# A change to a kernel

A Trainium2 kernel in raw Bass. Each change is traced through the code before it is run; then its result is given, and at the end why.

## The kernel

This version passes the check below. Parts that the changes do not touch are left out, as marked.

~~~python
from contextlib import ExitStack
import concourse.bass as bass
from concourse import mybir
F32 = mybir.dt.float32
F32R = mybir.dt.float32r
BF16 = mybir.dt.bfloat16
ALU = mybir.AluOpType
ACT = mybir.ActivationFunctionType
X_AXIS = mybir.AxisListType.X
P = 128
D = 256
KC = D // P
BATCH, SEQ = 2, 512
TOKENS = BATCH * SEQ
NT = TOKENS // P
QT = SEQ // P
EPS = 1e-5
HEADS0, DH0 = 16, 128
GROUP = 4
GROUPS = HEADS0 // GROUP
# ... lines 21 to 25 left out
HEADS1, DH1 = 16, 16
HM = P // DH1
# ... lines 28 to 30 left out
def program(nc, a):
    with ExitStack() as ctx:
# ... lines 33 to 36 left out
        bank = [ctx.enter_context(nc.psum_tensor(f"bank{i}", [P, 512], F32)) for i in range(8)]
        X = sb("X", [P, NT, D], F32)
        xnT_hi = sb("xnT_hi", [P, KC, TOKENS], F32R)
        xnT_lo = sb("xnT_lo", [P, KC, TOKENS], F32R)
# ... lines 41 to 43 left out
        FWORDS, RWORDS = 18944, 26624
# ... lines 45 to 63 left out
        def f(v):
            return v.bitcast(F32)
        stats = small[:, 0:48].rearrange("p (t s) -> p t s", t=NT)
# ... lines 67 to 69 left out
        s_x = [sem(f"s_x{i}") for i in range(2)]
        s_const = sem("s_const")
# ... lines 72 to 82 stand in the diff
            dve.wait_ge(s_aggr, NT * (n + 1))
            nc.vector.tensor_scalar(std, mean_var[:, :, 1], EPS, None, ALU.add).then_inc(s_eps, 1)
# ... lines 85 to 87 left out
            for t in range(NT):
                nc.vector.tensor_scalar(xn[:, t, :], X[:, t, :], mean_var[:, t, 0:1], rstd[:, t:t + 1],
                                        ALU.subtract, ALU.mult).then_inc(s_xn, 1)
            for r in range(4):
# ... lines 92 to 98 stand in the diff
            act.wait_ge(s_eps, n + 1)
            nc.scalar.activation(std, std, ACT.Sqrt).then_inc(s_std, 1)
# ... lines 101 to 118 stand in the diff
                   k_scaled=(KC * P,), prob=(4, TRI))
        wqk_raw, wv_raw, wo_raw = A["wqk_raw"], A["wv_raw"], A["wo_raw"]
        k_scaled, prob = A["k_scaled"], A["prob"]
        R = layout(rarena, RWORDS, wqk_hi=(GROUP, 2, KC, P), wqk_lo=(GROUP, 2, KC, P),
                   wv_hi=(KC, GROUP * P), wv_lo=(KC, GROUP * P), wo_hi=(GROUP, D), wo_lo=(GROUP, D),
                   qk_hi=(2, 2, SEQ), qk_lo=(2, 2, SEQ), v_hi=(BATCH, QT, GROUP * P), v_lo=(BATCH, QT, GROUP * P),
                   pT_hi=(2, SEQ), pT_lo=(2, SEQ), zT_hi=(GROUP, SEQ), zT_lo=(GROUP, SEQ))
        wqk_hi, wqk_lo, wv_hi, wv_lo, wo_hi, wo_lo = (R[n] for n in ("wqk_hi", "wqk_lo", "wv_hi", "wv_lo", "wo_hi", "wo_lo"))
        qk_hi, qk_lo, v_hi, v_lo = (R[n] for n in ("qk_hi", "qk_lo", "v_hi", "v_lo"))
# ... lines 128 to 155 left out
        def job_number(u, kind, i=0):
            return next(n for n, j in enumerate(JOBS) if (j[0], j[1], j[2]) == (u, kind, i))
        def last_value_job(b):
            return job_number(GROUP * b + 2, "v", QT - 1)
        def slot_jobs(u, step):
            return [(n, kind, i) for n, (uu, kind, i, s) in enumerate(JOBS) if uu == u and s == step]
        def back(g, u, k):
# ... lines 163 to 169 stand in the diff
                return gg, uu, UNITS * gg + uu
            def value_product(k, kt):
                gg, uu, v = unit(k)
                b, h = uu // GROUP, uu % GROUP
                pe.wait_ge(s_pT_lo, QT * v + kt + 1)
# ... lines 175 to 183 left out
                nc.tensor.matmul(out, v_lo[:, b, kt, hs], pT_hi[:, n, 0:w], start=False,
                                 stop=(kt == QT - 1)).then_inc(s_pv, 1)
            def output_product(gg, b, pair):
# ... lines 187 to 191 left out
                for t in range(2):
                    i = 2 * pair + t
                    ts = slice(i * P, (i + 1) * P)
                    for h in range(GROUP):
                        out = y_bank[:, t * D:(t + 1) * D]
                        nc.tensor.matmul(out, zT_hi[:, h, ts], wo_hi[:, h, :], start=(h == 0), stop=False)
                        nc.tensor.matmul(out, zT_hi[:, h, ts], wo_lo[:, h, :], start=False, stop=False)
# ... lines 199 to 205 stand in the diff
                    if not (first and u == TURNED and i < 2):
# ... lines 207 to 228 left out
                if has[0]:
                    for n, kind, j in slot_jobs(u, i):
# ... lines 231 to 245 left out
                        for m, (lhs, rhs) in enumerate(terms):
# ... lines 247 to 249 left out
                    value_product(TURNED, i - 1)
# ... lines 251 to 262 stand in the diff
                    if not (first and u == TURNED and i < 2):
                        act.wait_ge(s_pv, QT * v + i - 1)
                    w = SEQ - i * P
                    nc.scalar.activation(pT_hi[:, i % 2, 0:w], pT_bank[i % 2][:, 0:w], ACT.Identity).then_inc(s_pT_hi, 1)
                if has[SCORED]:
                    gg, uu, v = unit(SCORED)
                    act.wait_ge(s_max, QT * v + i + 1)
                    if not first or u >= 5:
                        act.wait_ge(s_pT, QT * (v - 3))
                    w = (i + 1) * P
                    nc.scalar.activation(prob[:, uu % 4, tri(i):tri(i) + w], score_bank[i % 2][:, 0:w], ACT.Exp,
                                         bias=neg_max[:, i:i + 1],
                                         accum_out=row_sum[:, uu % 2, i:i + 1]).then_inc(s_exp, 1)
                if i == 0 and has[FINISHED]:
                    gg, uu, v = unit(FINISHED)
                    act.wait_ge(s_pv, QT * (v + 1))
                    if not first or uu >= GROUP:
                        act.wait_ge(s_y, 2 * (BATCH * gg + uu // GROUP))
                    nc.scalar.activation(zT_hi[:, uu % GROUP, :], z_bank[:, :], ACT.Identity,
                                         bias=bias_now[:, uu, 2:3]).then_inc(s_z_hi, 1)
                if has[0]:
                    for n, kind, j in slot_jobs(u, i):
                        act.wait_ge(s_proj, NJ * g + n + 1)
                        b, h = u // GROUP, u % GROUP
                        out, bias = job_target(u, kind, j, qk_hi, v_hi), 0.0
                        if kind == "v":
                            if not first:
                                act.wait_ge(s_pv, QT * (UNITS * g - (GROUP if b == 0 else 0)))
                        else:
                            if not first or u >= 2:
                                act.wait_ge(s_score, QT * (UNITS * g + u - 1))
                            act.wait_ge(s_bias, UNITS * g + u + 1)
                            bias = bias_now[:, u, 0:1] if kind == "q" else bias_now[:, u, 1:2]
# ... lines 296 to 302 stand in the diff
                return gg, uu, UNITS * gg + uu
# ... lines 304 to 310 stand in the diff
                    if not (first and u == SCORED):
# ... lines 312 to 314 left out
                if has[TURNED]:
# ... lines 316 to 318 left out
                    nc.vector.tensor_tensor(pT_lo[:, i % 2, 0:w], pT_bank[i % 2][:, 0:w], f(pT_hi[:, i % 2, 0:w]),
                                            ALU.subtract).then_inc(s_pT_lo, 1)
                if i == 0 and has[FINISHED]:
                    gg, uu, v = unit(FINISHED)
                    dve.wait_ge(s_z_hi, v + 1)
                    nc.vector.scalar_tensor_tensor(
                        out=zT_lo[:, uu % GROUP, :], in0=z_bank[:, :],
                        scalar=bias_now[:, uu, 2:3],
                        in1=f(zT_hi[:, uu % GROUP, :]), op0=ALU.add, op1=ALU.subtract).then_inc(s_z_lo, 1)
# ... lines 328 to 333 left out
                if has[0]:
                    for n, kind, j in slot_jobs(u, i):
# ... lines 336 to 338 left out
                        if kind == "v":
                            nc.vector.tensor_tensor(lo, proj_bank[n % 2][:, :], f(hi), ALU.subtract).then_inc(s_proj_lo, 1)
# ... lines 341 to 357 left out
        def one(n):
            return scale0[:, 1:2].broadcast_to((P, n))
# ... lines 360 to 388 left out
        def normalise(pool, g, u, first=False):
# ... lines 390 to 396 left out
        def attn_pool_early(pool, g, first=False):
# ... lines 398 to 437 left out
        def attn_loads(sp, g, first=False):
# ... lines 439 to 454 left out
        RING = 4
# ... lines 456 to 459 left out
        QK_R, V_R, O_R = 2 * GROUP * 2 * KC * P, 2 * KC * GROUP * P, 2 * GROUP * D
        M0 = layout(rarena, QK_R, expert=(RING, 2 * HID), pick=(RING, P), lat_hi=(TOKENS,), lat_lo=(TOKENS,))
# ... lines 462 to 470 left out
        s_gate0, s_value0 = sem("s_gate0"), sem("s_value0")
# ... lines 472 to 477 left out
        s_zeros, s_acc, s_out0, s_out0_added = (sem(n) for n in ("s_zeros", "s_acc", "s_out0", "s_out0_added"))
# ... lines 479 to 486 left out
        def expert_loads(sp, e, par, first=False):
# ... lines 488 to 508 left out
        def expert_hi(pool, e, par, first=False):
# ... lines 510 to 519 left out
            nc.vector.tensor_scalar(M0["pick"][0:2 * E0, par, :],
                                    B0["pick"][0:2 * E0, bass.ds(e, 1), :].rearrange("p o n -> p (o n)"),
                                    1.0, None, ALU.mult).then_inc(s_pick, 1)
# ... lines 523 to 530 left out
        def front(pe, n, j):
            x, par = j % 2, j // 2
            half = slice(x * SEQ, (x + 1) * SEQ)
# ... lines 534 to 537 left out
            nc.tensor.matmul(bank[4 + x][:, :], M0["pick"][0:2 * E0, par, :], M0["wT"][0:2 * E0, half],
                             start=True, stop=True).then_inc(s_front, 1)
# ... lines 540 to 546 left out
        def mix0_logits():
            nc.tensor.wait_ge(s_m0_w, 1)
            nc.tensor.wait_ge(s_proj_lo, NJ * GROUPS)
# ... lines 550 to 557 left out
        def mix0_latent(x):
# ... lines 559 to 562 left out
            half = slice(x * SEQ, (x + 1) * SEQ)
            k = 0
            for ws, xs in (("down_hi", xnT_hi), ("down_hi", xnT_lo), ("down_lo", xnT_hi)):
                for c in range(KC):
                    mm = nc.tensor.matmul(bank[5 - x][:, :], M0[ws][:, c, :], xs[:, c, half],
# ... lines 568 to 586 stand in the diff
            for t in range(NT):
                mm = nc.tensor.transpose(bank[2 + t // 4][0:2 * E0, (t % 4) * P:(t % 4 + 1) * P],
                                         f(M0["w_split"][:, t, :]), ident[:, :])
                if t % 4 == 3:
                    mm.then_inc(s_wT_ps, 1)
        def mix0_tensor(pe):
            def block_of(k, first=False, last=False):
                for j in range(BLOCK):
# ... lines 595 to 597 left out
                    if not (first and j < 2):
# ... lines 599 to 604 stand in the diff
                            nc.tensor.matmul(bank[6 + x][0:LAT, :], zeros_bf[:, 0:LAT], zeros_bf[:, LAT:LAT + SEQ],
# ... lines 606 to 636 left out
        def mix0_sigmoid():
            nc.scalar.wait_ge(s_logit0, 1)
            nc.scalar.activation(B0["e"].rearrange("p t e -> p (t e)"), bank[4][:, 0:NT * E0], ACT.Exp,
                                 scale=-1.0).then_inc(s_e0, 1)
# ... lines 641 to 644 left out
        def mix0_shared_relu(x):
            nc.scalar.wait_ge(s_gate0, x + 1)
            nc.scalar.activation(N0["shared_gate"][:, x, :], bank[x][:, :], ACT.Relu).then_inc(s_relu, 1)
# ... lines 648 to 670 left out
        def mix0_choose(dve):
            e, p, b, left, top = (B0[n] for n in ("e", "p", "b", "left", "top"))
            dve.wait_ge(s_m0_raw, 16 * N_M0)
            dve.wait_ge(s_e0, 1)
            route0(dve, nc.vector.tensor_scalar(e, e, 1.0, None, ALU.add))
            route0(dve, nc.vector.reciprocal(p, e))
            route0(dve, nc.vector.tensor_tensor(b, p, B0["route_bias"].rearrange("p (o e) -> p o e", o=1)
                                                .broadcast_to((P, NT, E0)), ALU.add))
            for t in range(NT):
                nc.vector.max(top[:, t, :], b[:, t, :]).then_inc(s_route0, 1)
            route0_steps[0] += NT
            dve.wait_ge(s_route0, route0_steps[0])
            for t in range(NT):
                nc.vector.match_replace(left[:, t, :], top[:, t, :], b[:, t, :], -3.0e38).then_inc(s_route0, 1)
            route0_steps[0] += NT
# ... lines 686 to 699 left out
        def mix0_latent_lo(x):
            nc.vector.wait_ge(s_lat_hi, x + 1)
            half = slice(x * SEQ, (x + 1) * SEQ)
            nc.vector.tensor_tensor(M0["lat_lo"][:, half], bank[5 - x][:, :], f(M0["lat_hi"][:, half]),
                                    ALU.subtract).then_inc(s_lat_lo, 1)
        def mix0_shared_prod(x):
            nc.vector.wait_ge(s_relu, x + 1)
            nc.vector.wait_ge(s_value0, x + 1)
            nc.vector.tensor_tensor(N0["shared_prod"][:, x, :], bank[5 - x][:, :], N0["shared_gate"][:, x, :],
                                    ALU.mult).then_inc(s_prod, 1)
        def mix0_vector(dve):
# ... lines 711 to 713 left out
            def block_of(k, first=False, last=False):
                for j in range(BLOCK):
                    n = BLOCK * k + j
                    dve.wait_ge(s_relu, n + 3)
                    dve.wait_ge(s_value0, n + 3)
                    if not (first and j < RING):
                        dve.wait_ge(s_hid, n - 1)
                    nc.vector.tensor_tensor(G0["prod"][:, j % RING, :], bank[2 + j % 2][:, :], G0["gate"][:, j % RING, :],
                                            ALU.mult).then_inc(s_prod, 1)
# ... lines 723 to 729 left out
                    dve.wait_ge(s_front, n + 1)
# ... lines 731 to 742 stand in the diff
            for e in range(2):
                expert_hi(pool, e, e, first=True)
            for x in range(2):
                pool.wait_ge(s_prod, x + 1)
                nc.gpsimd.tensor_tensor(N0["shared_hid"][:, x * SEQ:(x + 1) * SEQ], N0["shared_prod"][:, x, :],
                                        N0["shared_gate"][:, x, :], ALU.mult).then_inc(s_hid, 1)
            def block_of(k, first=False, last=False):
                for j in range(BLOCK):
# ... lines 751 to 756 left out
                    nc.gpsimd.tensor_tensor(B0["hid"][:, j % RING, :], G0["prod"][:, j % RING, :],
                                            G0["gate"][:, j % RING, :], ALU.mult).then_inc(s_hid, 1)
            mix0_blocks(pool, block_of)
        M0_END = QK_R + V_R
        STEPS = BATCH * KC
        TILES = HM * QT
        L1a = layout(farena, FWORDS, rope=(4, SEQ), w_raw=(3, KC, D), cos=(SEQ,), sin=(SEQ,), blocks=(HM, DH1 + 1),
                     gate=(HEADS1,), w_out=(KC, D), rot=(2, KC, SEQ), low=(KC, SEQ), k_feat=(KC, SEQ),
                     memory=(STEPS, HM, DH1 + 1), q_feat=(STEPS, SEQ), k_rows=(NT, D),
                     values=(STEPS, QT, HM, DH1 + 1), attended=(STEPS, QT, HM, DH1 + 1))
        L1b = layout(farena, FWORDS, prob=(2, SEQ), head_values=(HM, QT, VW), z=(SEQ,), skip=(1024 + 552 + 1136,),
                     pT=(2, QT, SEQ))
        L1c = layout(farena, FWORDS, skip=(2048 + 1536 + 1024 + 136 + 16 + 512,), mixed=(KC, TOKENS), out=(2, 2, D),
                     inv=(2, 2, HEADS1), gates=(2, HEADS1))
# ... lines 771 to 781 stand in the diff
        neg_max1 = small[:, 112:116]
        N_L1 = 5
        C = DH1 + 1
        def l1_loads(sp):
            sp.wait_ge(s_hid, 2)
            sp.wait_ge(s_pT, QT * UNITS * GROUPS)
            for dst, name in ((L1a["w_raw"], "l1_w"), (L1a["cos"], "l1_cos"), (L1a["sin"], "l1_sin"),
                              (L1a["blocks"], "l1_blocks")):
                sp.dma_start(dst, a[name]).then_inc(s_l1_raw, 16)
            sp.dma_start(L1a["gate"], a["l1_gate"].broadcast_to((P, HEADS1))).then_inc(s_l1_raw, 16)
            sp.dma_start(L1a["w_out"], a["l1_w_out"]).then_inc(s_l1_out_raw, 16)
        def l1_pick_load(sp):
# ... lines 794 to 799 stand in the diff
            for w in range(3):
                flat = "p c d -> p (c d)"
                raw, hi, lo = (v[:, w, :, :].rearrange(flat) for v in (L1a["w_raw"], R1["w_hi"], R1["w_lo"]))
# ... lines 803 to 825 stand in the diff
                terms = [(l, r) for l, r in ((left[0], right[0]), (left[0], right[1]), (left[1], right[0]))]
                k = 0
                for l, r in terms:
                    for c in range(KC):
                        mm = nc.tensor.matmul(out, l(c), r(c), start=(k == 0), stop=(k == 2 * KC + 1))
# ... lines 831 to 935 stand in the diff
            if (first and n < lag) or (tail and lag <= n):
# ... lines 937 to 952 left out
            nc.tensor.matmul(out, R1["pick"][:, pr, 2 * w, :], R1["qk_hi"][:, w, bass.ds(s, 1), :]
                             .rearrange("p o t -> p (o t)"), start=True, stop=False)
            nc.tensor.matmul(out, R1["pick"][:, pr, 2 * w + 1, :], R1["qk_lo"][:, w, bass.ds(s, 1), :]
                             .rearrange("p o t -> p (o t)"), start=False, stop=True).then_inc(s_sel_k if w else s_sel_q, 1)
        def l1_tensor_slot(pe, s, n, first=False, tail=False):
# ... lines 958 to 983 left out
            if at:
                ss, t = at
                h, kt = t // QT, t % QT
# ... lines 987 to 1003 left out
        def l1_scalar_slot(act, s, n, first=False, tail=False):
# ... lines 1005 to 1040 left out
        def l1_vector_slot(dve, s, n, first=False, tail=False):
# ... lines 1042 to 1129 left out
        def mix_vector(dve):
            done = [0]
# ... lines 1132 to 1142 left out
            for t in range(NT):
# ... lines 1144 to 1154 left out
                for w, src in ((0, mem), (1, att)):
                    scale = inv[:, w, :].rearrange("p (m h o) -> p m h o", m=KC, o=1).broadcast_to((P, KC, HM, DH1))
# ... lines 1157 to 1186 left out
        def chunk_load(sp, k, c, first=False):
# ... lines 1188 to 1201 left out
        def split_chunk(pool, k, c, used, first=False):
# ... lines 1203 to 1238 left out
        def mix1_tensor(pe):
# ... lines 1240 to 1251 left out
            def projection(out, k, x):
                half = slice(x * SEQ, (x + 1) * SEQ)
# ... lines 1254 to 1275 left out
                nc.tensor.matmul(bank[2][:, :], M1["pick"][0:2 * E1, :], M1["wT"][0:2 * E1, x * SEQ:(x + 1) * SEQ],
                                 start=True, stop=True).then_inc(s_ex1, 1)
# ... lines 1278 to 1313 left out
        def mix1_scalar(act):
# ... lines 1315 to 1325 left out
            nc.scalar.activation(D1["w"], D1["w"], ACT.Exp).then_inc(s_exd1, 1)
            silu(0, 0, first=True)
            for x in range(2):
                act.wait_ge(s_wT1_ps, x + 1)
                nc.scalar.activation(M1["wT"][0:2 * E1, x * SEQ:(x + 1) * SEQ], bank[2 + x][0:2 * E1, :],
                                     ACT.Identity).then_inc(s_wT1, 1)
# ... lines 1332 to 1338 left out
        def mix1_vector(dve):
            done = [0]
            def step(ins):
                done[0] += 1
                ins.then_inc(s_route1, 1)
                dve.wait_ge(s_route1, done[0])
# ... lines 1345 to 1353 left out
                step(nc.vector.max(found[:, t, :], logit[:, t, 0:E1]))
# ... lines 1355 to 1361 stand in the diff
            step(nc.vector.tensor_tensor(w, w, left[:, :, 0:E1], ALU.mult))
            step(nc.vector.tensor_reduce(total, w, X_AXIS, ALU.add))
            step(nc.vector.reciprocal(total, total))
            step(nc.vector.tensor_tensor(w, w, wide(total.rearrange("p (t o) -> p t o", o=1)), ALU.mult))
            nc.vector.tensor_copy(M1["w_split"][:, :, 0:E1], w).then_inc(s_split1, 1)
            dve.wait_ge(s_split1, 1)
            nc.vector.tensor_tensor(M1["w_split"][:, :, E1:2 * E1], w, f(M1["w_split"][:, :, 0:E1]),
                                    ALU.subtract).then_inc(s_split1, 1)
            def pick(c):
                nc.vector.tensor_scalar(M1["pick"][0:2 * E1, :],
                                        B1["pick"][0:2 * E1, bass.ds(c, 1), :].rearrange("p o n -> p (o n)"),
                                        1.0, None, ALU.mult).then_inc(s_pick2, 1)
            def hidden(n, x, first=False):
# ... lines 1375 to 1378 left out
                nc.vector.tensor_tensor(D1["prod"][:, x, :], bank[1][:, :], D1["silu"][:, x, :], ALU.mult).then_inc(s_prod1, 1)
# ... lines 1380 to 1383 left out
                nc.vector.tensor_tensor(D1["hid"][:, x, :], bank[2][:, :], D1["prod"][:, x, :], ALU.mult).then_inc(s_hid1, 1)
# ... lines 1385 to 1403 left out
        def _(sp):
            for i in range(2):
                sp.dma_start(X[:, 4 * i:4 * i + 4, :], a["x"][:, 4 * i:4 * i + 4, :]).then_inc(s_x[i], 16)
            for dst, name in consts:
                sp.dma_start(dst[:], a[name]).then_inc(s_const, 16)
            sp.dma_start(bo_row[:], a["b_o"].broadcast_to((P, D))).then_inc(s_const, 16)
# ... lines 1410 to 1421 left out
            for r in range(4):
                sp.wait_ge(s_y1[r], 1)
                sp.dma_start(a["out"][:, 2 * r:2 * r + 2, :], X[:, 2 * r:2 * r + 2, :]).then_inc(s_out, 16)
            sp.wait_ge(s_out, 64)
        @block.tensor
        def _(pe):
            norm_tensor(pe, 0)
            pe.wait_ge(s_xnl, 4)
            for u in range(UNITS):
                attn_tensor_slot(pe, 0, u, first=True)
            with pe.Fori(1, GROUPS) as g:
                for u in range(UNITS):
                    attn_tensor_slot(pe, g, u)
            mix0_logits()
# ... lines 1436 to 1447 stand in the diff
            l1_run(pe, l1_tensor_slot)
# ... lines 1449 to 1451 left out
        def _(act):
            norm_scalar(act, 0)
            act.wait_ge(s_bk, 1)
            for u in range(UNITS):
                attn_scalar_slot(act, 0, u, first=True)
            with act.Fori(1, GROUPS) as g:
                for u in range(UNITS):
                    attn_scalar_slot(act, g, u)
            mix0_sigmoid()
# ... lines 1461 to 1475 stand in the diff
        @block.vector
        def _(dve):
            norm_vector(dve, 0)
            dve.wait_ge(s_const, 16 * N_CONST)
            nc.vector.tensor_scalar(bias_qkv[:, 1, :], bias_qkv[:, 1, :], scale0[:, 0:1], None, ALU.mult).then_inc(s_bk, 1)
            dve.wait_ge(s_bk, 1)
            nc.vector.tensor_copy(bias_now[:, 0, :], bias_qkv[:, :, 0]).then_inc(s_bias, 1)
            for u in range(UNITS):
                attn_vector_slot(dve, 0, u, first=True)
# ... lines 1485 to 1502 stand in the diff
            l1_run(dve, l1_vector_slot)
# ... lines 1504 to 1517 left out
def kernel(**inputs):
# ... lines 1519 to 1557 left out
    pick = np.zeros((P, 4, 4, P), np.float32)
# ... lines 1559 to 1593 left out
~~~

## The check

Each version is built for the chip and then run in the instruction-level simulator with its race detector on. The run must end, and the outputs must be finite and agree with the reference within bounds. A version can fail by a data race, a semaphore race, a deadlock, NaN or inf, wrong values, a read of memory that it has not written, or a refusal by the build. The simulator fills memory that was never written with NaN and refuses most reads of bytes that still belong to an earlier tile.

## Change 1, to the kernel above

~~~diff
--- before.py
+++ after.py
@@ -72,11 +72,14 @@
         s_stats, s_aggr, s_eps, s_std, s_rstd = (sem(n) for n in ("s_stats", "s_aggr", "s_eps", "s_std", "s_rstd"))
         s_xn, s_xnt, s_xnh, s_xnl = (sem(n) for n in ("s_xn", "s_xnt", "s_xnh", "s_xnl"))
         xn = layout(farena, FWORDS, skip=(FWORDS - NT * D,), xn=(NT, D))["xn"]
+        def norm_stats(t):
+            nc.vector.bn_stats(stats[:, t, :], X[:, t, :]).then_inc(s_stats, 1)
         def norm_vector(dve, n):
-            for t in range(NT):
-                if n == 0 and t % 4 == 0:
-                    dve.wait_ge(s_x[t // 4], 16)
-                nc.vector.bn_stats(stats[:, t, :], X[:, t, :]).then_inc(s_stats, 1)
+            if n == 0:
+                for t in range(NT):
+                    if t % 4 == 0:
+                        dve.wait_ge(s_x[t // 4], 16)
+                    norm_stats(t)
             for t in range(NT):
                 dve.wait_ge(s_stats, NT * n + t + 1)
                 nc.vector.bn_aggr(mean_var[:, t, :], stats[:, t, :]).then_inc(s_aggr, 1)
@@ -92,7 +95,7 @@
                 k = 4 * n + r
                 dve.wait_ge(s_xnh, k + 1)
                 nc.vector.tensor_tensor(xnT_lo[:, :, 2 * P * r:2 * P * (r + 1)],
-                                        bank[r % 2][:, :].rearrange("p (c t) -> p c t", c=KC),
+                                        bank[r][:, :].rearrange("p (c t) -> p c t", c=KC),
                                         f(xnT_hi[:, :, 2 * P * r:2 * P * (r + 1)]),
                                         ALU.subtract).then_inc(s_xnl, 1)
         def norm_scalar(act, n):
@@ -101,18 +104,16 @@
             for r in range(4):
                 act.wait_ge(s_xnt, 4 * n + r + 1)
                 nc.scalar.activation(xnT_hi[:, :, 2 * P * r:2 * P * (r + 1)],
-                                     bank[r % 2][:, :].rearrange("p (c t) -> p c t", c=KC),
+                                     bank[r][:, :].rearrange("p (c t) -> p c t", c=KC),
                                      ACT.Identity).then_inc(s_xnh, 1)
         def norm_tensor(pe, n):
             if n == 0:
                 pe.wait_ge(s_const, 16 * N_CONST)
             for r in range(4):
                 pe.wait_ge(s_xn, NT * n + 2 * r + 2)
-                if r >= 2:
-                    pe.wait_ge(s_xnl, 4 * n + r - 1)
                 for c in range(KC):
                     for t in range(2):
-                        mm = nc.tensor.transpose(bank[r % 2][:, (2 * c + t) * P:(2 * c + t + 1) * P],
+                        mm = nc.tensor.transpose(bank[r][:, (2 * c + t) * P:(2 * c + t + 1) * P],
                                                  xn[:, 2 * r + t, c * P:(c + 1) * P], ident[:, :])
                 mm.then_inc(s_xnt, 1)
         A = layout(farena, FWORDS, wqk_raw=(GROUP, 2, KC, P), wv_raw=(KC, GROUP * P), wo_raw=(GROUP, D),
@@ -163,7 +164,7 @@
             return (g, u - k) if u >= k else (g - 1, u - k + UNITS)
         def tri(i):
             return P * i * (i + 1) // 2
-        def attn_tensor_slot(pe, g, u, first=False, tail=False):
+        def attn_tensor_slot(pe, g, u, first=False, tail=False, steps=range(QT)):
             has = [not tail or k > u for k in range(DEPTH)] if not first else [u >= k for k in range(DEPTH)]
             def unit(k):
                 gg, uu = back(g, u, k)
@@ -199,7 +200,7 @@
                         mm = nc.tensor.matmul(out, zT_lo[:, h, ts], wo_hi[:, h, :], start=False,
                                               stop=(h == GROUP - 1))
                 mm.then_inc(s_y, 1)
-            for i in range(QT):
+            for i in steps:
                 if has[TURNED]:
                     gg, uu, v = unit(TURNED)
                     pe.wait_ge(s_prob, QT * (v + 1))
@@ -251,12 +252,12 @@
                 if u % GROUP == GROUP - 1 and i >= 2 and has[FINISHED]:
                     gg, uu, _ = unit(FINISHED)
                     output_product(gg, uu // GROUP, i - 2)
-        def attn_scalar_slot(act, g, u, first=False, tail=False):
+        def attn_scalar_slot(act, g, u, first=False, tail=False, steps=range(QT)):
             has = [not tail or k > u for k in range(DEPTH)] if not first else [u >= k for k in range(DEPTH)]
             def unit(k):
                 gg, uu = back(g, u, k)
                 return gg, uu, UNITS * gg + uu
-            for i in range(QT):
+            for i in steps:
                 if has[TURNED]:
                     gg, uu, v = unit(TURNED)
                     act.wait_ge(s_pT, QT * v + i + 1)
@@ -296,7 +297,7 @@
                         nc.scalar.activation(out, proj_bank[n % 2][:, :], ACT.Identity, bias=bias).then_inc(s_proj_hi, 1)
         def job_target(u, kind, j, qk, v):
             return v[:, u // GROUP, j, :] if kind == "v" else qk[:, u % 2, 0 if kind == "q" else 1, :]
-        def attn_vector_slot(dve, g, u, first=False, tail=False):
+        def attn_vector_slot(dve, g, u, first=False, tail=False, steps=range(QT)):
             has = [not tail or k > u for k in range(DEPTH)] if not first else [u >= k for k in range(DEPTH)]
             def unit(k):
                 gg, uu = back(g, u, k)
@@ -304,7 +305,7 @@
             if has[0] and not (first and u == 0):
                 nc.vector.tensor_copy(bias_now[:, u, :], bias_qkv[:, :, bass.ds(GROUP * g + u % GROUP, 1)]
                                       .rearrange("p w o -> p (w o)")).then_inc(s_bias, 1)
-            for i in range(QT):
+            for i in steps:
                 if has[SCORED]:
                     gg, uu, v = unit(SCORED)
                     dve.wait_ge(s_score, QT * v + i + 1)
@@ -568,19 +569,19 @@
                                           start=(k == 0), stop=(k == 2 * KC + 1))
                     k += 1
             mm.then_inc(s_lat, 1)
-        def mix0_shared(x):
+        def mix0_shared(x, w):
             half = slice(x * SEQ, (x + 1) * SEQ)
             nc.tensor.wait_ge(s_m0_w, 3)
             nc.tensor.wait_ge(s_exp, QT * UNITS * GROUPS)
             nc.tensor.wait_ge(s_lat_lo, x + 1)
-            for w, out, done in ((1, bank[x], s_gate0), (0, bank[5 - x], s_value0)):
-                k = 0
-                for ws, xs in (("gate_up_hi", xnT_hi), ("gate_up_hi", xnT_lo), ("gate_up_lo", xnT_hi)):
-                    for c in range(KC):
-                        mm = nc.tensor.matmul(out[:, :], M0[ws][:, w, c, :], xs[:, c, half],
-                                              start=(k == 0), stop=(k == 2 * KC + 1))
-                        k += 1
-                mm.then_inc(done, 1)
+            out = bank[x] if w else bank[5 - x]
+            k = 0
+            for ws, xs in (("gate_up_hi", xnT_hi), ("gate_up_hi", xnT_lo), ("gate_up_lo", xnT_hi)):
+                for c in range(KC):
+                    mm = nc.tensor.matmul(out[:, :], M0[ws][:, w, c, :], xs[:, c, half],
+                                          start=(k == 0), stop=(k == 2 * KC + 1))
+                    k += 1
+            mm.then_inc(s_gate0 if w else s_value0, 1)
         def mix0_turn_weights():
             nc.tensor.wait_ge(s_split0, 2)
             nc.tensor.wait_ge(s_pT_lo, QT * UNITS * GROUPS)
@@ -599,6 +600,8 @@
                         pe.wait_ge(s_weighted, n - 1)
                     front(pe, n, j)
                     if first and j == 1:
+                        attn_tensor_slot(pe, GROUPS, 3, tail=True, steps=(1, 2, 3))
+                    if first and j == 2:
                         pe.wait_ge(s_y_added, ATTN_DONE)
                         pe.wait_ge(s_zeros, 1)
                         for x in range(2):
@@ -731,12 +734,17 @@
                     dve.wait_ge(s_prod, n + 3)
                     nc.vector.tensor_tensor(G0["prod"][:, j % RING, :], bank[4 + j % 2][:, :], G0["prod"][:, j % RING, :],
                                             ALU.mult).then_inc(s_weighted, 1)
+                    if first and j == 1:
+                        attn_vector_slot(dve, GROUPS, 3, tail=True, steps=(1, 2, 3))
             mix0_blocks(dve, block_of)
             for r in range(NT // 2):
                 dve.wait_ge(s_out0, r + 1)
                 rows = X[:, 2 * r:2 * r + 2, :]
                 nc.vector.tensor_tensor(rows, bank[r][:, :].rearrange("p (t d) -> p t d", t=2), rows,
                                         ALU.add).then_inc(s_out0_added, 1)
+                dve.wait_ge(s_out0_added, r + 1)
+                norm_stats(2 * r)
+                norm_stats(2 * r + 1)
         def mix0_pool(pool):
             nc.gpsimd.memset(zeros_bf[:, :], 0.0).then_inc(s_zeros, 1)
             pool.wait_ge(s_proj, NJ * GROUPS)
@@ -771,11 +779,11 @@
         pick_raw = layout(farena, FWORDS, skip=(FWORDS - 4 * 4 * P - 584,), pick=(4, 4, P))["pick"]
         R1 = layout(rarena, RWORDS, skip=(M0_END,), w_hi=(3, KC, D), w_lo=(3, KC, D), qk_hi=(2, STEPS, SEQ), qk_lo=(2, STEPS, SEQ),
                     pick=(4, 4, P), pairs=(2, 4, SEQ))
-        names = ("s_l1_raw s_l1_out_raw s_l1_tmp s_l1_w s_pick1 s_ones s_proj1 s_rope s_rot s_hi1 s_min1 s_exp1 s_lo1 s_feat "
+        names = ("s_l1_raw s_l1_out_raw s_l1_tmp s_l1_w s_pick1 s_ones s_proj1 s_rope s_rot s_hi1 s_neg1 s_exp1 s_lo1_even s_lo1_odd s_feat "
                  "s_kT s_k_rows s_v1 s_values s_mem_ps s_mem s_sel_q s_sel_k s_pair_q s_pair_k s_hv s_score1 s_max1 "
                  "s_prob1 s_pT1 s_pT_even s_pT_odd s_pv1 s_z1 s_zT1 s_att s_gates s_memout s_inv1 s_mix_a s_mix_b "
                  "s_mix s_mixT s_mixT_sb s_wo1 s_att_added").split()
-        (s_l1_raw, s_l1_out_raw, s_l1_tmp, s_l1_w, s_pick1, s_ones, s_proj1, s_rope, s_rot, s_hi1, s_min1, s_exp1, s_lo1, s_feat,
+        (s_l1_raw, s_l1_out_raw, s_l1_tmp, s_l1_w, s_pick1, s_ones, s_proj1, s_rope, s_rot, s_hi1, s_neg1, s_exp1, s_lo1_even, s_lo1_odd, s_feat,
          s_kT, s_k_rows, s_v1, s_values, s_mem_ps, s_mem, s_sel_q, s_sel_k, s_pair_q, s_pair_k, s_hv, s_score1, s_max1,
          s_prob1, s_pT1, s_pT_even, s_pT_odd, s_pv1, s_z1, s_zT1, s_att, s_gates, s_memout, s_inv1, s_mix_a, s_mix_b,
          s_mix, s_mixT, s_mixT_sb, s_wo1, s_att_added) = (sem(n) for n in names)
@@ -794,6 +802,10 @@
             sp.wait_ge(s_out0_added, 4)
             sp.wait_ge(s_xnt, 8)
             sp.dma_start(pick_raw, a["l1_pick"]).then_inc(s_l1_out_raw, 16)
+        CHUNKS = 2 * BATCH * KC
+        rope_pair = [L1a["rope"][:, 0:2, :], L1a["rope"][:, 2:4, :],
+                     L1a["w_raw"].rearrange("p w c d -> p (w c d)")[:, 0:2 * SEQ].rearrange("p (k t) -> p k t", k=2)]
+        rot = L1a["rot"].rearrange("p a c t -> p (a c) t")
         def l1_pool_project(pool):
             pool.wait_ge(s_l1_raw, 16 * N_L1)
             pool.wait_ge(s_y_added, ATTN_DONE)
@@ -803,23 +815,30 @@
                 nc.gpsimd.tensor_tensor(hi, raw, one(KC * D), ALU.mult).then_inc(s_l1_tmp, 1)
                 pool.wait_ge(s_l1_tmp, w + 1)
                 nc.gpsimd.tensor_tensor(lo, raw, f(hi), ALU.subtract).then_inc(s_l1_w, 1)
-            for j in range(2 * BATCH):
-                pool.wait_ge(s_rope, 4 * (j + 1))
-                if j >= 2:
-                    pool.wait_ge(s_feat, j - 1)
-                rot, t = L1a["rot"], L1a["rope"]
-                nc.gpsimd.tensor_tensor(rot[:, j % 2, 0, :], t[:, 0, :], t[:, 1, :], ALU.subtract).then_inc(s_rot, 1)
-                nc.gpsimd.tensor_tensor(rot[:, j % 2, 1, :], t[:, 2, :], t[:, 3, :], ALU.add).then_inc(s_rot, 1)
-                if j == 0:
-                    pool.wait_ge(s_l1_out_raw, 32)
-                    nc.gpsimd.tensor_tensor(R1["pick"].rearrange("p a b c -> p (a b c)"),
-                                            pick_raw.rearrange("p a b c -> p (a b c)"), one(16 * P),
-                                            ALU.mult).then_inc(s_pick1, 1)
-                    pool.wait_ge(s_pick1, 1)
-                    nc.gpsimd.memset(L1a["values"].rearrange("p s k h c -> p (s k h) c")[:, :, DH1:C], 1.0).then_inc(s_ones, 1)
-            pool.wait_ge(s_rot, 4 * BATCH)
-            pool.wait_ge(s_lo1, 2 * BATCH)
+            pool.wait_ge(s_out0_added, 4)
+            nc.gpsimd.memset(L1a["values"].rearrange("p s k h c -> p (s k h) c")[:, :, DH1:C], 1.0).then_inc(s_ones, 1)
+            for c in range(CHUNKS + 1):
+                if c < CHUNKS:
+                    pool.wait_ge(s_rope, 2 * (c + 1))
+                    if c >= 4:
+                        pool.wait_ge(s_feat, c - 3)
+                    t = rope_pair[c % 3]
+                    nc.gpsimd.tensor_tensor(rot[:, c % 4, :], t[:, 0, :], t[:, 1, :],
+                                            ALU.add if c % 2 else ALU.subtract).then_inc(s_rot, 1)
+                if c % 2:
+                    rotated_lo(pool, nc.gpsimd, c - 1, s_lo1_even)
+            pool.wait_ge(s_l1_out_raw, 32)
+            nc.gpsimd.tensor_tensor(R1["pick"].rearrange("p a b c -> p (a b c)"),
+                                    pick_raw.rearrange("p a b c -> p (a b c)"), one(16 * P),
+                                    ALU.mult).then_inc(s_pick1, 1)
+            pool.wait_ge(s_rot, CHUNKS)
             nc.gpsimd.memset(L1b["head_values"], 0.0).then_inc(s_ones, 1)
+            pool.wait_ge(s_pick1, 1)
+        def rotated_lo(eng, ops, c, done):
+            b, w, m = c // 4, c // 2 % 2, c % 2
+            eng.wait_ge(s_hi1, c + 1)
+            ops.tensor_tensor(R1["qk_lo"][:, w, KC * b + m, :], rot[:, c % 4, :],
+                              f(R1["qk_hi"][:, w, KC * b + m, :]), ALU.subtract).then_inc(done, 1)
         def l1_tensor_project(pe):
             pe.wait_ge(s_xnl, 8)
             def three(out, left, right, k0=True):
@@ -831,105 +850,127 @@
                         k += 1
                 return mm
             def turn_keys(b):
-                pe.wait_ge(s_feat, 2 * b + 2)
+                pe.wait_ge(s_feat, 4 * b + 4)
                 if b:
                     pe.wait_ge(s_k_rows, 2)
                 for tt in range(QT):
                     for m in range(KC):
-                        mm = nc.tensor.transpose(bank[6 + tt // 2][:, ((tt % 2) * KC + m) * P:((tt % 2) * KC + m + 1) * P],
+                        mm = nc.tensor.transpose(bank[tt // 2][:, ((tt % 2) * KC + m) * P:((tt % 2) * KC + m + 1) * P],
                                                  L1a["k_feat"][:, m, tt * P:(tt + 1) * P], ident[:, :])
                     if tt % 2:
                         mm.then_inc(s_kT, 1)
-            for j in range(2 * BATCH):
+            def project(j):
                 b, w = j // 2, j % 2
                 half = slice(b * SEQ, (b + 1) * SEQ)
+                pe.wait_ge(s_xnl, 6 + 2 * b)
                 if j < 2:
                     pe.wait_ge(s_l1_w, j + 1)
-                if j >= 2:
+                else:
                     pe.wait_ge(s_rope, 4 * (j - 1))
                 for m in range(KC):
-                    mm = three(bank[2 * (j % 2) + m][:, :],
+                    mm = three(bank[4 + 2 * (j % 2) + m][:, :],
                                [lambda c, v=v, m=m: v[:, w, c, m * P:(m + 1) * P] for v in (R1["w_hi"], R1["w_lo"])],
                                [lambda c, v=v: v[:, c, half] for v in (xnT_hi, xnT_lo)])
                 mm.then_inc(s_proj1, 1)
+            def project_values(j):
+                pe.wait_ge(s_xnl, min(8, 7 + j))
                 if j == 0:
                     pe.wait_ge(s_l1_w, 3)
+                if j >= 2:
+                    pe.wait_ge(s_values, 2 * (j - 1))
                 for t in (2 * j, 2 * j + 1):
-                    if j >= 2:
-                        pe.wait_ge(s_values, 2 * (j - 1))
-                    mm = three(bank[4 + j % 2][:, (t % 2) * D:(t % 2 + 1) * D],
+                    mm = three(bank[2 + j % 2][:, (t % 2) * D:(t % 2 + 1) * D],
                                [lambda c, v=v: v[:, c, t * P:(t + 1) * P] for v in (xnT_hi, xnT_lo)],
                                [lambda c, v=v: v[:, 2, c, :] for v in (R1["w_hi"], R1["w_lo"])])
                 mm.then_inc(s_v1, 1)
-                if j == 3:
-                    turn_keys(0)
+            def memory(b):
+                pe.wait_ge(s_values, QT * (b + 1))
+                pe.wait_ge(s_k_rows, 2 * b + 2)
+                if b:
+                    pe.wait_ge(s_values, NT)
+                for m in range(KC):
+                    st = KC * b + m
+                    for kt in range(QT):
+                        mm = nc.tensor.matmul(bank[4 + st][:, 0:HM * C], L1a["k_rows"][:, QT * b + kt, m * P:(m + 1) * P],
+                                              L1a["values"][:, st, kt, :, :].rearrange("p h c -> p (h c)"),
+                                              start=(kt == 0), stop=(kt == QT - 1))
+                    mm.then_inc(s_mem_ps, 1)
+            project(0)
+            project(1)
+            project_values(0)
+            project(2)
+            project_values(1)
+            project(3)
+            turn_keys(0)
+            project_values(2)
+            project_values(3)
             turn_keys(1)
-            pe.wait_ge(s_values, NT)
             pe.wait_ge(s_ones, 1)
-            pe.wait_ge(s_k_rows, 4)
-            pe.wait_ge(s_rope, 16)
-            for st in range(STEPS):
-                b, m = st // KC, st % KC
-                for kt in range(QT):
-                    mm = nc.tensor.matmul(bank[st][:, 0:HM * C], L1a["k_rows"][:, QT * b + kt, m * P:(m + 1) * P],
-                                          L1a["values"][:, st, kt, :, :].rearrange("p h c -> p (h c)"),
-                                          start=(kt == 0), stop=(kt == QT - 1))
-                mm.then_inc(s_mem_ps, 1)
+            pe.wait_ge(s_rope, 2 * CHUNKS)
+            memory(0)
+            memory(1)
+            pe.wait_ge(s_lo1_even, CHUNKS // 2)
+            pe.wait_ge(s_lo1_odd, CHUNKS // 2)
+            pe.wait_ge(s_pick1, 1)
+            pe.wait_ge(s_mem, STEPS)
         def l1_scalar_project(act):
             def copy_values(j):
                 act.wait_ge(s_v1, j + 1)
                 for t in (2 * j, 2 * j + 1):
                     b, kt = t // QT, t % QT
                     nc.scalar.activation(L1a["values"][:, KC * b:KC * (b + 1), kt, :, 0:DH1],
-                                         bank[4 + j % 2][:, (t % 2) * D:(t % 2 + 1) * D]
+                                         bank[2 + j % 2][:, (t % 2) * D:(t % 2 + 1) * D]
                                          .rearrange("p (m h d) -> p m h d", m=KC, h=HM), ACT.Identity).then_inc(s_values, 1)
             def copy_keys(b):
                 for r in range(2):
                     act.wait_ge(s_kT, 2 * b + r + 1)
                     nc.scalar.activation(L1a["k_rows"][:, QT * b + 2 * r:QT * b + 2 * r + 2, :],
-                                         bank[6 + r][:, :].rearrange("p (t d) -> p t d", t=2),
+                                         bank[r][:, :].rearrange("p (t d) -> p t d", t=2),
                                          ACT.Identity).then_inc(s_k_rows, 1)
-            act.wait_ge(s_xnh, 8)
-            for j in range(2 * BATCH):
-                b, w = j // 2, j % 2
-                act.wait_ge(s_rot, 2 * (j + 1))
-                nc.scalar.activation(R1["qk_hi"][:, w, KC * b:KC * (b + 1), :], L1a["rot"][:, j % 2, :, :],
-                                     ACT.Identity).then_inc(s_hi1, 1)
-                if j == 0:
+            for c in range(CHUNKS):
+                b, w, m = c // 4, c // 2 % 2, c % 2
+                act.wait_ge(s_rot, c + 1)
+                if c >= 2:
+                    act.wait_ge(s_feat, c - 1)
+                nc.scalar.activation(L1a["low"][:, m, :], rot[:, c % 4, :], ACT.Relu, scale=-1.0).then_inc(s_neg1, 1)
+                nc.scalar.activation(R1["qk_hi"][:, w, KC * b + m, :], rot[:, c % 4, :], ACT.Identity).then_inc(s_hi1, 1)
+                act.wait_ge(s_neg1, c + 1)
+                nc.scalar.activation(L1a["low"][:, m, :], L1a["low"][:, m, :], ACT.Exp, scale=-1.0).then_inc(s_exp1, 1)
+                if c == 2:
                     act.wait_ge(s_ones, 1)
-                copy_values(j)
-                act.wait_ge(s_min1, j + 1)
-                nc.scalar.activation(L1a["low"], L1a["low"], ACT.Exp).then_inc(s_exp1, 1)
-            copy_keys(0)
+                if c in (2, 4, 6, 7):
+                    copy_values((c - 1) // 2)
+                if c == 6:
+                    copy_keys(0)
             copy_keys(1)
             nc.scalar.activation(L1a["gate"], L1a["gate"], ACT.Exp, scale=-1.0).then_inc(s_gates, 1)
         def l1_vector_project(dve):
             dve.wait_ge(s_l1_raw, 16 * N_L1)
-            for j in range(2 * BATCH):
-                b, w = j // 2, j % 2
-                dve.wait_ge(s_proj1, j + 1)
-                if j:
-                    dve.wait_ge(s_rot, 2 * j)
-                q0, q1 = bank[2 * (j % 2)][:, :], bank[2 * (j % 2) + 1][:, :]
-                for k, (x, y) in enumerate(((q0, "cos"), (q1, "sin"), (q1, "cos"), (q0, "sin"))):
-                    nc.vector.tensor_tensor(L1a["rope"][:, k, :], x, L1a[y], ALU.mult).then_inc(s_rope, 1)
-                rot = L1a["rot"][:, j % 2, :, :]
-                dve.wait_ge(s_rot, 2 * (j + 1))
-                if j:
-                    dve.wait_ge(s_feat, j)
-                nc.vector.tensor_scalar(L1a["low"], rot, 0.0, None, ALU.min).then_inc(s_min1, 1)
-                dve.wait_ge(s_hi1, j + 1)
-                nc.vector.tensor_tensor(R1["qk_lo"][:, w, KC * b:KC * (b + 1), :], rot,
-                                        f(R1["qk_hi"][:, w, KC * b:KC * (b + 1), :]), ALU.subtract).then_inc(s_lo1, 1)
-                dve.wait_ge(s_exp1, j + 1)
-                if j == 3:
-                    dve.wait_ge(s_kT, 2)
-                out = L1a["k_feat"] if w else L1a["q_feat"][:, KC * b:KC * (b + 1), :]
-                nc.vector.scalar_tensor_tensor(out=out, in0=rot, scalar=0.0, in1=L1a["low"], op0=ALU.max,
-                                               op1=ALU.add).then_inc(s_feat, 1)
+            dve.wait_ge(s_l1_w, 3)
+            for c in range(CHUNKS + 2):
+                if c < CHUNKS:
+                    j, m = c // 2, c % 2
+                    dve.wait_ge(s_proj1, j + 1)
+                    if c >= 3:
+                        dve.wait_ge(s_rot, c - 2)
+                    q0, q1 = bank[4 + 2 * (j % 2)][:, :], bank[4 + 2 * (j % 2) + 1][:, :]
+                    products = ((q1, "cos"), (q0, "sin")) if m else ((q0, "cos"), (q1, "sin"))
+                    for k, (x, y) in enumerate(products):
+                        nc.vector.tensor_tensor(rope_pair[c % 3][:, k, :], x, L1a[y], ALU.mult).then_inc(s_rope, 1)
+                if c >= 2:
+                    d = c - 2
+                    b, w, m = d // 4, d // 2 % 2, d % 2
+                    if m:
+                        rotated_lo(dve, nc.vector, d, s_lo1_odd)
+                    dve.wait_ge(s_exp1, d + 1)
+                    if d == 6:
+                        dve.wait_ge(s_kT, 2)
+                    out = L1a["k_feat"][:, m, :] if w else L1a["q_feat"][:, KC * b + m, :]
+                    nc.vector.scalar_tensor_tensor(out=out, in0=rot[:, d % 4, :], scalar=0.0, in1=L1a["low"][:, m, :],
+                                                   op0=ALU.max, op1=ALU.add).then_inc(s_feat, 1)
             for st in range(STEPS):
                 dve.wait_ge(s_mem_ps, st + 1)
-                nc.vector.tensor_tensor(L1a["memory"][:, st, :, :].rearrange("p h c -> p (h c)"), bank[st][:, 0:HM * C],
+                nc.vector.tensor_tensor(L1a["memory"][:, st, :, :].rearrange("p h c -> p (h c)"), bank[4 + st][:, 0:HM * C],
                                         L1a["blocks"].rearrange("p h c -> p (h c)"), ALU.mult).then_inc(s_mem, 1)
         LAG_S, LAG_T, LAG_V = 4, 6, 11
         def behind(s, n, lag, first, tail):
@@ -1355,7 +1396,7 @@
             step(nc.vector.tensor_copy(wanted[:, :, 0:2], found[:, :, 0:2]))
             for t in range(NT):
                 step(nc.vector.match_replace(left[:, t, 0:14], wanted[:, t, :], logit[:, t, 0:14], TAKEN))
-            dve.wait_ge(s_exp1, 2 * BATCH)
+            dve.wait_ge(s_exp1, CHUNKS)
             nc.vector.tensor_tensor(w, logit[:, :, 0:E1], wide(found[:, :, 0:1]), ALU.subtract).then_inc(s_exd1, 1)
             step(nc.vector.tensor_tensor(left[:, :, 0:E1], left[:, :, 0:E1], logit[:, :, 0:E1], ALU.not_equal))
             dve.wait_ge(s_exd1, 2)
@@ -1436,12 +1477,14 @@
             mix0_latent(0)
             attn_tensor_slot(pe, GROUPS, 0, tail=True)
             mix0_latent(1)
-            attn_tensor_slot(pe, GROUPS, 1, tail=True)
-            mix0_shared(0)
-            attn_tensor_slot(pe, GROUPS, 2, tail=True)
-            mix0_shared(1)
+            for x in range(2):
+                attn_tensor_slot(pe, GROUPS, 1 + x, tail=True, steps=(0,))
+                mix0_shared(x, 1)
+                attn_tensor_slot(pe, GROUPS, 1 + x, tail=True, steps=(1,))
+                mix0_shared(x, 0)
+                attn_tensor_slot(pe, GROUPS, 1 + x, tail=True, steps=(2, 3))
             mix0_turn_weights()
-            attn_tensor_slot(pe, GROUPS, 3, tail=True)
+            attn_tensor_slot(pe, GROUPS, 3, tail=True, steps=(0,))
             mix0_tensor(pe)
             norm_tensor(pe, 1)
             l1_tensor_project(pe)
@@ -1461,15 +1504,16 @@
             mix0_latent_hi(0)
             attn_scalar_slot(act, GROUPS, 0, tail=True)
             mix0_latent_hi(1)
-            attn_scalar_slot(act, GROUPS, 1, tail=True)
-            mix0_shared_relu(0)
-            attn_scalar_slot(act, GROUPS, 2, tail=True)
-            mix0_shared_relu(1)
+            for x in range(2):
+                attn_scalar_slot(act, GROUPS, 1 + x, tail=True, steps=(0, 1))
+                mix0_shared_relu(x)
+                attn_scalar_slot(act, GROUPS, 1 + x, tail=True, steps=(2, 3))
+            attn_scalar_slot(act, GROUPS, 3, tail=True)
             mix0_weights_out()
-            attn_scalar_slot(act, GROUPS, 3, tail=True)
             mix0_scalar(act)
             norm_scalar(act, 1)
             l1_scalar_project(act)
+            act.wait_ge(s_ones, 2)
             l1_run(act, l1_scalar_slot)
             mix_scalar(act)
             mix1_scalar(act)
@@ -1485,18 +1529,16 @@
             with dve.Fori(1, GROUPS) as g:
                 for u in range(UNITS):
                     attn_vector_slot(dve, g, u)
+            mix0_choose(dve)
             mix0_latent_lo(0)
             attn_vector_slot(dve, GROUPS, 0, tail=True)
             mix0_latent_lo(1)
-            mix0_choose(dve)
-            attn_vector_slot(dve, GROUPS, 1, tail=True)
             mix0_route(dve)
-            mix0_shared_prod(0)
-            attn_vector_slot(dve, GROUPS, 2, tail=True)
-            mix0_shared_prod(1)
-            attn_vector_slot(dve, GROUPS, 3, tail=True)
+            for x in range(2):
+                attn_vector_slot(dve, GROUPS, 1 + x, tail=True)
+                mix0_shared_prod(x)
+            attn_vector_slot(dve, GROUPS, 3, tail=True, steps=(0,))
             mix0_vector(dve)
-            dve.wait_ge(s_out0_added, 4)
             norm_vector(dve, 1)
             l1_vector_project(dve)
             dve.wait_ge(s_ones, 2)
~~~

### Trace

1. Inventory, in diff order:
- `norm_stats` is factored out; `norm_vector` computes statistics only for n=0.
- Norm uses `bank[r]` (0..3) in place of `bank[r % 2]`, on three engines; PE drops its `s_xnl` wait.
- The three attention slots gain `steps`.
- `mix0_shared(x, w)` does one of two products per call (`bank[x]` or `bank[5-x]`).
- In `mix0_tensor` the rest of tail slot 3 moves to j==1, and the zeroing of banks 6 and 7 to j==2. DVE runs its part after its j==1 product.
- The output loop of `mix0_vector` runs bn_stats per r.
- `s_min1` and `s_lo1` give way to `s_neg1`, `s_lo1_even` and `s_lo1_odd`.
- Layer 1 projection is cut into CHUNKS=8 on Pool, ACT and DVE (PE keeps four `project` jobs), with `rope_pair` (3) and `rot` (4). Projections use banks 4..7, values 2 and 3, key transposes 0 and 1, memory 4..7.
- `mix1_vector` waits for `s_exp1` at CHUNKS.
- The PE, ACT and DVE main streams are re-ordered; ACT gains `s_ones, 2`.

2. Norm statistics. For n=1, `bn_aggr` waits for `NT*n+t+1` = 9..16. The output loop adds two counts per r over 4 r, so `s_stats` reaches 16. Each pair reads rows 2r and 2r+1 after `dve.wait_ge(s_out0_added, r + 1)`, so the write to X has completed. That loop also ends at 4, which covers the removed `dve.wait_ge(s_out0_added, 4)`.

3. Norm banks. Could a transpose overwrite a bank still being read? Within one norm each r has its own bank, so the removed `s_xnl` wait protected nothing that remains. At n=1, banks 0..3 were read by the DVE adds into X. PE waits for `s_xn`, raised after those adds had met `s_out0_added`. At n=0, `pe.wait_ge(s_xnl, 4)` stands before the first attention slot. Closed.

4. Layer 1 buffers, in words: rope 0..2048, w_raw 2048..3584, rot 5272..7320, low 7320..8344, k_feat 8344..9368, values 14008..16184, attended 16184..18360. xn starts at 16896 and pick_raw at 16312. The early memset of values therefore misses xn and pick_raw, and it waits for `s_out0_added, 4`. `rope_pair[2]` is 2048..3072, inside w_raw. Pool reads those raw words while splitting, and `dve.wait_ge(s_l1_w, 3)` comes before any DVE product. The first use is c=2, which closes it.

5. Ring run, c=0..7. DVE c=0,1,2 fills pairs 0,1,2. At c=3 it waits for `s_rot` 1, so pair 0 has been read; at c=7, for 5, which covers chunk 4 in pair 1. Pool at c=4 waits for `s_feat` 1 before rewriting rot[0].
- Chunk 0's rot readers are Relu and Identity on ACT, `rotated_lo` and the feature op.
- The feature op waits for `s_exp1` 1, issued behind both ACT reads on a strict FIFO engine (the Trainium skill, PSUM page).
- Even `rotated_lo` runs on Pool at c=1; before the rewrite at c=4, `rotated_lo(2)` at c=3 waits for `s_hi1` 3, which ACT raises only after `s_rot` 3, and Pool issued that increment after `rotated_lo(0)`. Odd ones precede the feature op on DVE.

`low[m]` at c=2 waits for `s_feat` 1, the reader of c=0.

6. Could these rings lock? At c=1 Pool does rot 1, then `rotated_lo(0)` needs `s_hi1` 1. ACT at c=0 needs only `s_rot` 1. DVE at c=2 needs no `s_rot`, then feature 0 needs `s_exp1` 1. In the middle, Pool c=5 needs `s_rope` 12 and `s_feat` 2; DVE c=5 needs `s_rot` 3, and feature 1 was issued at c=3. At the end, Pool c=7 runs `rotated_lo(6)`; c=8 does nothing. Each low count ends at 4, matching `CHUNKS // 2`. No cycle.

7. PE against them. `project(2)` needs `s_rope` 4 (chunks 0 and 1), `project(3)` needs 8. `turn_keys(0)` needs `s_feat` 4: chunks 2 and 3 are w=1, b=0, the right keys. `project_values(2)` needs `s_values` 2, copied by ACT at c=2; (3) needs 4, copied at c=4. ACT at c=6 waits for `s_v1` 3 and `s_kT` 2, which need only `s_feat` 4 and ACT c=3. DVE d=6 rewrites k_feat after `s_kT` 2. `turn_keys(1)` has `s_feat` 8 and `s_k_rows` 2. All advance.

8. Banks there. The retained `pe.wait_ge(s_xnl, 8)` frees norm banks 0..3 before any projection. Value banks 2 and 3 are guarded as in step 7. `memory` reuses 4..7 after `s_rope, 2 * CHUNKS`, and DVE reads `bank[4 + st]` accordingly. PE ends with `s_mem, STEPS`, so the next phase cannot write those banks first.

9. Arithmetic. Chunk m=0 is q0·cos − q1·sin, and m=1 is q1·cos + q0·sin, as before. `Relu(-x)` then `Exp(-low)` gives exp(min(x,0)); adding max(x,0) keeps the feature. Relu is listed in the exp set.

10. Reused memory after projection. Printed sizes and skips suggest head_values covers the second half of rope. Its memset waits for `s_rot, CHUNKS`, so all pairs are consumed. ACT and DVE now both wait for `s_ones` 2. attended overlaps pick_raw, but PE holds at `s_pick1` 1. Both low counts reach PE.

11. Tail of attention, slots 1 and 2. PE runs step 0, gate, step 1, value, steps 2 and 3; ACT runs steps 0 and 1, relu, steps 2 and 3. Relu needs a gate issued before PE step 1. DVE finishes the slot, then multiplies; its `s_value0` came before PE steps 2 and 3. `mix0_shared` needs `s_lat_lo` x+1, and DVE does both before slot 1. `mix0_choose` now leads, needing `s_e0` from ACT's first tail item and `s_logit0` from PE's first. The load waits and the addresses of its B0 buffers are left out; no printed line shows a conflict.

12. Slot 3. ACT now runs it before `mix0_weights_out`. PE's step 0 follows the weight transposes and does not need that copy. At j==1 PE issues front(1), then the output products; DVE adds y after its second product, which needs `s_front` 2, already issued. At j==2 PE waits for `s_y_added` and then zeros. Could an accumulation precede the zeroing, or DVE's j==1 product need a matmul placed behind the slot? Those lines are left out, so no fault can be drawn from them.

13. `s_exp1` counts one per chunk, so CHUNKS=8 is reachable. No printed line still uses `s_min1` or `s_lo1`.

14. The riskiest new access is `rope_pair[2]` over w_raw, closed by `dve.wait_ge(s_l1_w, 3)`. Next is the slot 3 move, whose surroundings are partly hidden. No printed line yields a fault, so the version should pass.

Verdict before the run: it passes the check (chance of passing: 77 in 100).

### Result

The version passed the check.

## Why change 1 passed

A near version failed with a data race:

~~~text
PsumBankConflict: PSUM bank conflict (core 0): Activation READ(bank4) and the earlier PE WRITE(bank4) both use PSUM bank 4, partitions 0-31, and nothing orders them: the earlier instruction is PE instruction #2556 and engine Activation is only synchronized with PE instructions through #2550.
Prior Instruction I-2512 :  PE Matmult out=[dt.float32@bank4_set:[[512, 128], [1, 512]]] in=[dt.float32r@xnT_hi_set+1536:[[2048, 128], [1, 512]], dt.float32r@rarena_set+7936:[[26624, 128], [1, 128]]] start_tensor_calc=False stop_tensor_calc=True tile_size=(128, 128) tile_position=(0, 0) 
[cut]
~~~

From that version to this one:

~~~diff
--- before.py
+++ after.py
@@ -920,5 +920,5 @@
                     b, kt = t // QT, t % QT
                     nc.scalar.activation(L1a["values"][:, KC * b:KC * (b + 1), kt, :, 0:DH1],
-                                         bank[4 + j % 2][:, (t % 2) * D:(t % 2 + 1) * D]
+                                         bank[2 + j % 2][:, (t % 2) * D:(t % 2 + 1) * D]
                                          .rearrange("p (m h d) -> p m h d", m=KC, h=HM), ACT.Identity).then_inc(s_values, 1)
             def copy_keys(b):
@@ -926,5 +926,5 @@
                     act.wait_ge(s_kT, 2 * b + r + 1)
                     nc.scalar.activation(L1a["k_rows"][:, QT * b + 2 * r:QT * b + 2 * r + 2, :],
-                                         bank[6 + r][:, :].rearrange("p (t d) -> p t d", t=2),
+                                         bank[r][:, :].rearrange("p (t d) -> p t d", t=2),
                                          ACT.Identity).then_inc(s_k_rows, 1)
             for c in range(CHUNKS):
~~~

The easiest break was the renumbering of PSUM banks in the layer 1 projection. `project` now writes `bank[4 + 2 * (j % 2) + m]`, and `project_values` writes `bank[2 + j % 2]`. The ACT reader must follow, and here `copy_values` reads `bank[2 + j % 2]`. Its `act.wait_ge(s_v1, j + 1)` orders it behind exactly the products it reads, and `project_values` at j >= 2 waits for `s_values` before reusing a bank.

In the near version the reader still named `bank[4 + j % 2]`. `copy_values(0)` waits only for `s_v1` 1, after which PE issues `project(2)`, whose m=0 half goes into bank 4. The message fits: its matmul reads `xnT_hi_set+1536`, which is c=1 of the b=1 half, so the pair is likely `copy_values(0)` against the last product of `project(2)` at m=0. Six products fill that half, matching #2550 to #2556.

The second hunk is the same repair for keys: `turn_keys` writes `bank[tt // 2]` and `copy_keys` reads `bank[r]`. Failure of that line alone: not run.

The deciding rule, from message and PSUM page alike: two engines using one bank and quadrant must be ordered.

On a chip. No chip run of this version is shown, and a pass in the simulator leaves that open.

The trace in hindsight. The forecast was right. Steps 7 and 8 come closest to deciding it: the counts `s_values` 2 and 4, `s_feat` 4 and `s_k_rows` 2 recount correctly. They check when the banks are reused but never quote the bank in `copy_values` or `copy_keys`; step 1 lists 2, 3, 0 and 1 and step 8 names value banks 2 and 3, but neither compares the writer's bank with the reader's, so the place where the near version broke went untested.



Step 10 guesses the span of `head_values`, since `VW` is not printed. Steps 11 and 12 rest partly on left-out lines. The pass settles, for the simulator only, their doubts about the early `mix0_choose` and the slot 3 move. Step 14 names `rope_pair[2]` as riskiest; `dve.wait_ge(s_l1_w, 3)` does close that.

To carry over. When a change renumbers PSUM banks for a producer, compare the bank expression in every consumer on the other engines with it, and confirm that the semaphore the consumer waits on covers the writes to that same bank, whether they raise it or an instruction ordered after them does.
